# A change to a kernel

A Trainium2 kernel in raw Bass. Each change is traced through the code before it is run; then its result is given, and at the end why.

## The inputs

From the reference program:

~~~python
kernel_name = 'mk_macaron_d2_jaxref_r8_976b0c'
~~~

The reference program's inputs, by name, type and shape:

~~~text
L0_attn_x: float32 [16, 512, 128]
L0_attn_qkv_w: float32 [128, 384]
L0_attn_qkv_b: float32 [384]
L0_attn_proj_w: float32 [128, 128]
L0_attn_proj_b: float32 [128]
L0_ffn_gate_w: float32 [16, 128]
L0_ffn_gate_b: float32 [16]
L0_ffn_We1: float32 [16, 128, 64]
L0_ffn_be1: float32 [16, 64]
L0_ffn_We2: float32 [16, 64, 128]
L0_ffn_be2: float32 [16, 128]
L0_ffn_We3: float32 [16, 128, 64]
L0_ffn_be3: float32 [16, 64]
L0_ffn_ws1: float32 [128, 128]
L0_ffn_bs1: float32 [128]
L0_ffn_ws2: float32 [128, 128]
L0_ffn_bs2: float32 [128]
L0_ffn_ws3: float32 [128, 128]
L0_ffn_bs3: float32 [128]
L1_attn_Wq: float32 [128, 16, 64]
L1_attn_Wk: float32 [128, 16, 64]
L1_attn_Wv: float32 [128, 16, 64]
L1_attn_Wo: float32 [16, 64, 128]
L1_attn_proj: float32 [64, 64]
L1_attn_W1: float32 [128, 512]
L1_attn_b1: float32 [512]
L1_attn_W2: float32 [512, 128]
L1_attn_b2: float32 [128]
L1_attn_ln1_g: float32 [128]
L1_attn_ln1_b: float32 [128]
L1_attn_ln2_g: float32 [128]
L1_attn_ln2_b: float32 [128]
L1_ffn_signatures_raw: float32 [64, 128]
L1_ffn_knot_values: float32 [8]
L1_ffn_temperature: float32 [1]
L1_ffn_compress_w1: float32 [128, 32]
L1_ffn_compress_b1: float32 [32]
L1_ffn_compress_w2: float32 [32, 2]
L1_ffn_compress_b2: float32 [2]
L1_ffn_spline_w1: float32 [64, 2, 16]
L1_ffn_spline_b1: float32 [64, 16]
L1_ffn_spline_w2: float32 [64, 16, 1]
L1_ffn_spline_b2: float32 [64, 1]
L1_ffn_directions: float32 [64, 128]
L1_ffn_norm_gamma: float32 [128]
L1_ffn_norm_beta: float32 [128]
L1_ffn_output_scale: float32 [1]
~~~

## The kernel

This version passes the check below. Parts that the changes do not touch are left out, as marked.

~~~python
from contextlib import ExitStack, contextmanager
from itertools import islice
import numpy as np
import concourse.bass as bass
from concourse import mybir
F32 = mybir.dt.float32
F32R = mybir.dt.float32r
U32 = mybir.dt.uint32
ALU = mybir.AluOpType
ACT = mybir.ActivationFunctionType
AX = mybir.AxisListType.X
P = 128
C = 128
TILES = 4
GROUP = TILES * P
# ... lines 16 to 18 left out
        self.sem, self.n = ctx.semaphore(name), 0
    def at(self, instruction):
        self.n += 1
        instruction.then_inc(self.sem, 1)
        return self.n
def signals(nc, ctx, part, names):
    return [ctx.semaphore(f"{part}_{n}") for n in names.split()]
# ... lines 26 to 31 left out
class Held:
    def __init__(self, nc):
        self.nc, self.semaphores = nc, []
    def semaphore(self, name):
# ... lines 36 to 43 left out
    def ring(self, name, n, shape, dt=F32):
        return [self.sb(f"{name}{i}", shape, dt) for i in range(n)]
    def pairs(self, name, n, shape):
        return [(self.sb(f"{name}h{i}", shape, F32R), self.sb(f"{name}l{i}", shape, F32R)) for i in range(n)]
    def ps(self, name, cols=512):
# ... lines 49 to 51 left out
def group(ap):
    return ap.rearrange("p (t c) -> p t c", t=TILES)
# ... lines 54 to 67 left out
def turn(pe, bank, src, ident, cols=C):
    for t in range(TILES):
        last = pe.transpose(bank[0:cols, t * P:(t + 1) * P], src[:, t, 0:cols], ident[:, :])
    return last
def turn_back(pe, bank, src, ident, rows=C):
    for t in range(TILES):
        last = pe.transpose(bank[:, t * P:t * P + rows], src[0:rows, t * P:(t + 1) * P], ident[0:rows, 0:rows])
# ... lines 75 to 80 left out
    def __init__(self, mem, depth, tag=""):
        self.stats = mem.ring(tag + "stats", depth, [P, TILES, 6])
        self.mv = mem.ring(tag + "mv", depth, [P, TILES, 2])
        self.rstd = mem.ring(tag + "rstd", depth, [P, TILES])
        self.depth = depth
def norm_stats(v, st, nb, i, src, eps, var):
    stats, mv, rstd = nb.stats[i % nb.depth], nb.mv[i % nb.depth], nb.rstd[i % nb.depth]
# ... lines 88 to 94 left out
def norm_root(p, nb, i, K):
    rstd = nb.rstd[i % nb.depth]
    return p.tensor_tensor(rstd[:, :], rstd[:, :], K["minus_half"][:, 0:TILES], ALU.pow)
def norm_apply(v, nb, i, dst, src):
    mv, rstd = nb.mv[i % nb.depth], nb.rstd[i % nb.depth]
    for t in range(TILES):
        last = v.tensor_scalar(dst[:, t, :], src[:, t, :], mv[:, t, 0:1], rstd[:, t:t + 1], ALU.subtract, ALU.mult)
    return last
# ... lines 103 to 108 left out
CHUNKS = EXPERTS * INTER // P + 1
GROUPS4, PER_GROUP = 4, 4
def ffn0_tensors(sb):
    pair = lambda name, shape: (sb(name + "_hi", shape, F32R), sb(name + "_lo", shape, F32R))
# ... lines 113 to 140 left out
        self.st = Steps(nc, ctx, name + "_chain")
def ffn0(nc, S, name, X, W, K, groups, first=0):
    mem = Memory(nc, name)
    ident, st = K["ident"], S.st
    end = first + groups
    nb = NormBuffers(mem, 2)
    xn = mem.ring("xn", 2, [P, GROUP])
    pair = mem.pairs("x", 4, [P, GROUP])
# ... lines 149 to 155 left out
                **{k: mem.sb(f"c{i}_" + k, [P, TILES])[:, :] for k in ("mx", "sum", "best")}} for i in range(2)]
# ... lines 157 to 161 left out
    xg = lambda i: X[:, i - first, :, :]
    def vector(v):
# ... lines 164 to 168 left out
        def normed(i):
# ... lines 170 to 182 left out
            m = st.at(v.tensor_reduce(r["mx"], lg, AX, ALU.max))
# ... lines 184 to 258 left out
        def gated(i, c):
            n = E9(i, c)
            s1, b3 = h1[n % 4], up[(2 * n + 1) % 4]
            dst = hc[n % 4] if c == CHUNKS - 1 else h3[n % 3]
# ... lines 263 to 266 left out
            v.scalar_tensor_tensor(dst[:, :], b3[:, :], W["b13"][:, 1, c:c + 1], s1[:, :], ALU.add, ALU.mult).then_inc(S.gl, 1)
        def weighed(i, c):
# ... lines 269 to 273 left out
            v.tensor_tensor(hc[n % 4][:, :], cwb[:, :], h3[n % 3][:, :], ALU.mult).then_inc(S.hc, 1)
        def added(i):
            v.wait_ge(S.yo, i + 1)
            v.tensor_tensor(xg(i), xg(i), group(misc[:, :]), ALU.add).then_inc(S.add, 1)
# ... lines 278 to 303 left out
    def pool(p):
        for i in range(first, end):
            p.wait_ge(S.var, i + 1)
            norm_root(p, nb, i, K).then_inc(S.rstd, 1)
    def scalar(a):
        def high(i):
            a.wait_ge(S.xT, i + 1)
            if i - 4 >= first:
                a.wait_ge(S.up3, E9(i - 3, 0))
            a.activation(pair[i % 4][0][:, :], misc[:, :], ACT.Copy).then_inc(S.xh, 1)
# ... lines 314 to 318 left out
        def exps(i):
            e = routing[i % 2]["e"]
            a.wait_ge(S.sh, i + 1)
            a.activation(e, e, ACT.Exp).then_inc(S.ex, 1)
# ... lines 323 to 327 left out
        def out(i):
            a.wait_ge(S.acc, i + 1)
            if i - 2 >= first:
                a.wait_ge(S.yo, i - 1)
            a.activation(yT[i % 2][:, :], acc[:, :], ACT.Identity, scale=0.5, bias=W["bs2"][:, :]).then_inc(S.y, 1)
# ... lines 333 to 339 left out
        for i in range(first, end):
            for c in range(CHUNKS):
# ... lines 342 to 345 left out
                a.activation(h1[n % 4][:, :], up[2 * n % 4][:, :], ACT.Silu, bias=W["b13"][:, 0, c:c + 1]).then_inc(S.sil, 1)
# ... lines 347 to 357 left out
    def tensor(pe):
        def turned(i):
            pe.wait_ge(S.xn, i + 1)
# ... lines 361 to 364 left out
            turn(pe, misc, group(xn[i % 2][:, :]), ident).then_inc(S.xT, 1)
        def gate(i):
# ... lines 367 to 369 left out
            pairs3(pe, misc[0:EXPERTS, :], [w[:, :] for w in W["gate"]], [x[:, :] for x in pair[i % 4]]).then_inc(S.lg, 1)
# ... lines 371 to 395 left out
        def down(n):
            i, c = divmod(n, CHUNKS)
# ... lines 398 to 413 left out
        for i in range(first, end):
            x = [p[:, :] for p in pair[i % 4]]
            for c in range(CHUNKS):
# ... lines 417 to 425 left out
                if c < CHUNKS - 1:
# ... lines 427 to 430 left out
                    pe.matmul(cwb[:, :], K["spread"][:, c, :], combT[i % 2][:, :], start=True, stop=True).then_inc(S.cw, 1)
# ... lines 432 to 444 left out
    with nc.Block() as block:
        block.vector(vector)
        block.gpsimd(pool)
        block.scalar(scalar)
        block.tensor(tensor)
    mem.close()
HEADS, HDIM = 16, 8
UNITS = 4
# ... lines 453 to 462 stand in the diff
def attn0(nc, ctx, name, X, A, K, groups):
    mem = Memory(nc, name)
# ... lines 465 to 478 stand in the diff
    qb, kb = mem.ring("q", 3, [P, UNITS, GROUP], F32R), mem.ring("k", 3, [P, UNITS, GROUP], F32R)
    vxb = mem.ring("vx", 3, [P, TILES, HEADS, BLOCK])
# ... lines 481 to 495 stand in the diff
                         ((("t", g - LAG),) if g >= LAG else ()) + ((("s", g + 1),) if g + 1 < total else ())]
    use_number = {use: n for n, use in enumerate(uses)}
    pair = lambda kind, k: banks[use_number[kind, k] % 3]
    def place(k):
        b, n = divmod(k, STEPS)
        return b, n // 8, n % 8 // 2, n % 2 * 2
    def pair_free(pe, kind, k):
        n = use_number[kind, k] - 3
        if n >= 0:
            kind, k = uses[n]
            if kind == "s":
                pe.wait_ge(mx, k + 1)
            else:
                pe.wait_ge(p_, k + 1)
    def uses_of_misc():
        yield from (("x", 0), ("q", 0), ("k", 0), ("v", 0))
        for m in range(groups + 3):
# ... lines 513 to 534 stand in the diff
        n = misc_number[kind, k]
        if n:
            kind, k = misc_uses[n - 1]
            if kind == "x":
                pe.wait_ge(xc, k + 1)
            if kind == "q":
                pe.wait_ge(qr, k + 1)
            if kind == "k":
                pe.wait_ge(kr, k + 1)
            if kind == "v":
                pe.wait_ge(vx, k + 1)
            if kind == "maxima":
                pe.wait_ge(mr, k + 1)
            if kind == "out":
                pe.wait_ge(on, k + 1)
            if kind == "final":
                pe.wait_ge(fc, k + 1)
# ... lines 552 to 572 stand in the diff
            v.wait_ge(s_, k + 1)
            v.tensor_reduce(top[b % 2][:, t, h:h + 2], pair("s", k)[:, :].rearrange("p (h n) -> p h n", h=2), AX, ALU.max).then_inc(mx, 1)
        def maxima(b):
            tp = top[b % 2][:, :, :].rearrange("p t (u j) -> p t j u", u=UNITS)
            rows = mtb[:, :, :].rearrange("p t (j r) -> p t j r", j=4)
# ... lines 578 to 583 stand in the diff
            for t in range(TILES):
                last = v.scalar_tensor_tensor(rows[:, t, :, 1:8:2], tp[:, t, :, :], -1.0, rows[:, t, :, 0:8:2].bitcast(F32), ALU.mult, ALU.subtract)
            last.then_inc(mt, 1)
        def divided(w):
            b, u = divmod(w, UNITS)
            ov = misc[:, :].rearrange("p (t j r) -> p t j r", t=TILES, j=4)
            o = otok[b % 2][:, :].rearrange("p (t h d) -> p t h d", t=TILES, d=HDIM)
            rc = rec[w % 2]
            v.wait_ge(oTT, w + 1)
            if u == 0 and b >= 2:
                v.wait_ge(fT, b - 1)
            m = st.at(v.reciprocal(rc[:, :, :], ov[:, :, :, HDIM]))
            v.wait_ge(st.sem, m)
            v.tensor_tensor(o[:, :, 4 * u:4 * u + 4, :], ov[:, :, :, 0:HDIM], rc[:, :, :].unsqueeze(3).to_broadcast([P, TILES, 4, HDIM]), ALU.mult).then_inc(on, 1)
        def ended(b):
            v.wait_ge(fp, b + 1)
# ... lines 600 to 609 stand in the diff
                if m < groups:
# ... lines 611 to 631 stand in the diff
            if b:
                p.wait_ge(written, 16 * PRODUCTS * b)
            m = gs.at(p.tensor_copy(hi[:, :], raw[:, :]))
            p.wait_ge(gs.sem, m)
            p.tensor_tensor(lo[:, :], raw[:, :], hi[:, :].bitcast(F32), ALU.subtract).then_inc(done, 1)
# ... lines 637 to 677 stand in the diff
                sp.wait_ge(dm[(b - 1) % 3], 64 * ((b - 1) // 3 + 1))
            sp.dma_start(spread_m.rearrange("j r n -> (j r) n"), mrow[b % 2][:, :].bitcast(F32)).then_inc(wm, 16)
            sp.wait_ge(wm, 16 * (b + 1))
            for j in range(4):
                sp.dma_start(qb[b % 3][BLOCK * j + SUMMED:BLOCK * j + SHIFTED, :, :].bitcast(F32), spread_m[j, 0:2 * UNITS, :].rearrange("(u e) n -> e u n", e=2)).then_inc(dm[b % 3], 16)
        operands(0)
        for m in range(groups + 1):
            if m:
                maxima(m - 1)
# ... lines 687 to 699 stand in the diff
                a.wait_ge(vp, b)
            a.activation(xcol[:, :], misc[:, :], ACT.Copy).then_inc(xc, 1)
        def raw_q(b):
            a.wait_ge(qp, b + 1)
            if b:
                a.wait_ge(ql, b)
            a.activation(qraw[:, :], misc[:, :], ACT.Identity, bias=A["bqk"][:, 0:1]).then_inc(qr, 1)
        def raw_k(b):
            a.wait_ge(kp, b + 1)
            if b:
                a.wait_ge(kl, b)
# ... lines 711 to 719 stand in the diff
            if b >= 2:
                a.wait_ge(wm, 16 * (b - 1))
# ... lines 722 to 732 stand in the diff
        def final(b):
            a.wait_ge(fT, b + 1)
# ... lines 735 to 775 stand in the diff
            misc_free(pe, "x", b)
# ... lines 777 to 782 stand in the diff
            pe.matmul(misc[:, :], A["qkv"][:, C:2 * C], xcol[:, :], start=True, stop=True).then_inc(kp, 1)
        def project_v(b):
            misc_free(pe, "v", b)
            for t in range(TILES):
                last = pe.matmul(misc[:, t * P:(t + 1) * P], xcol[:, t * P:(t + 1) * P], A["qkv"][:, 2 * C:3 * C], start=True, stop=True)
            last.then_inc(vp, 1)
# ... lines 789 to 796 stand in the diff
                last = pe.matmul(pair("s", k)[:, (j - j0) * 512:(j - j0 + 1) * 512], qb[b % 3][r, u, t * P:(t + 1) * P], kb[b % 3][r, u, :], start=True, stop=True)
            last.then_inc(s_, 1)
        def again(k):
            b, u, t, j0 = place(k)
            if k % STEPS == 0:
                pe.wait_ge(dm[b % 3], 64 * (b // 3 + 1))
            pair_free(pe, "t", k)
            for j in (j0, j0 + 1):
# ... lines 805 to 820 stand in the diff
            misc_free(pe, "maxima", b)
            for t in range(TILES):
                last = pe.transpose(misc[:, t * P:(t + 1) * P], mtb[:, t, :].bitcast(F32), ident[:, :])
            last.then_inc(mT, 1)
        def out(w):
            pe.wait_ge(oT, w + 1)
            misc_free(pe, "out", w)
            turn_back(pe, misc, oTb[w % 2], ident).then_inc(oTT, 1)
        def final(b):
            pe.wait_ge(on, UNITS * (b + 1))
            misc_free(pe, "final", b)
            turn(pe, misc, group(otok[b % 2][:, :]), ident).then_inc(fT, 1)
        def projected(b):
            pe.wait_ge(fc, b + 1)
            misc_free(pe, "proj", b)
            for t in range(TILES):
                last = pe.matmul(misc[:, t * P:(t + 1) * P], ocol[:, t * P:(t + 1) * P], A["proj"][:, :], start=True, stop=True)
            last.then_inc(fp, 1)
        turned(0)
        project_q(0)
        project_k(0)
        project_v(0)
        scores(0)
        for m in range(groups + 2):
            new, old, now = m + 1 < groups, m >= 2, 1 <= m <= groups
            for n in range(STEPS):
                k = STEPS * m + n - LAG
                if 0 <= k < total:
# ... lines 849 to 878 stand in the diff
        block.gpsimd(pool)
        block.scalar(scalar)
        block.tensor(tensor)
    mem.close()
def constant_tensors(sb):
    return {"ident": sb("ident", [P, P]), "order": sb("order", [P, 16]), "minus_half": sb("minus_half", [P, 16]),
            "spread": sb("spread", [P, CHUNKS - 1, P], F32R)}
def setup0(nc, ctx, d, X, K, W, A, groups):
    mem = Memory(nc, "setup")
    xin, w0, zero, made = signals(nc, ctx, "setup", "xin w0 zero made")
    ready, turned = signals(nc, ctx, "setup", "ready turned")
    st, gs = Steps(nc, ctx, "setup_chain"), Steps(nc, ctx, "setup_pool")
# ... lines 891 to 893 left out
    spread = mem.sb("spread", [P, CHUNKS - 1, P])
    bank = mem.ps("bank")
# ... lines 896 to 901 left out
    def sync(sp):
        def load(out, in_, words=False):
            sp.dma_start(out, in_, allow_slow_non_contiguous=words).then_inc(w0, 16)
# ... lines 905 to 915 left out
        for k, (e, s) in enumerate((("L0_ffn_be1", "L0_ffn_bs1"), ("L0_ffn_be3", "L0_ffn_bs3"))):
# ... lines 917 to 922 left out
        sp.wait_ge(zero, 1)
        load(b2[0:EXPERTS, :], d["L0_ffn_be2"])
        load(b2[EXPERTS:2 * EXPERTS, :], d["L0_ffn_be2"])
    def pool(p):
        def select(ap, **kw):
            p.wait_ge(gs.sem, gs.n)
            gs.at(p.affine_select(out=ap, in_=ap, compare_op=ALU.not_equal, fill=1.0, **kw))
# ... lines 930 to 934 left out
        gs.at(p.memset(spread[:, :, :], 0.0))
        view = spread[:, :, :].rearrange("p c (e i) -> p c e i", e=2)
# ... lines 937 to 940 left out
    def vector(v):
        v.memset(b2[:, :], 0.0).then_inc(zero, 1)
        v.wait_ge(made, 1)
        st.at(v.tensor_copy(K["spread"][:, :, :], spread[:, :, :]))
# ... lines 945 to 949 left out
        st.at(v.tensor_scalar(W["bs2"][:, :], W["bs2"][:, :], 0.5, None, ALU.mult))
# ... lines 951 to 978 left out
TOKENS = 15
def ffn1_tensors(sb):
    pair = lambda name, shape: (sb(name + "_hi", shape, F32R), sb(name + "_lo", shape, F32R))
# ... lines 982 to 992 left out
        self.st = Steps(nc, ctx, name + "_chain")
# ... lines 994 to 1001 left out
def ffn1(nc, S, name, X, V, K, groups):
    mem = Memory(nc, name)
    ident, st = K["ident"], S.st
    quads = groups // QUAD
    steps = FINISH + groups + 2
    nb, nb2 = NormBuffers(mem, 2), NormBuffers(mem, 2, "o")
    nmr, nmr2 = mem.ring("nmr", 2, [P, TILES]), mem.ring("onmr", 2, [P, TILES])
    xn = mem.ring("xn", TOKENS, [P, GROUP])
    pair = mem.pairs("x", 2, [P, GROUP])
# ... lines 1011 to 1022 left out
    obank, pbank = mem.ps("obank"), mem.ps("pbank")
    dbank = [mem.ps(f"dbank{i}") for i in range(2)]
    xg = lambda i: X[:, i, :, :]
# ... lines 1026 to 1028 left out
    def vector(v):
# ... lines 1030 to 1032 left out
        def stats(buffers, i, src, var):
            stats_, mv, rstd = (r[i % 2] for r in (buffers.stats, buffers.mv, buffers.rstd))
# ... lines 1035 to 1042 left out
            v.tensor_scalar(rstd[:, :], mv[:, :, 1], 1e-5, None, ALU.add).then_inc(var, 1)
# ... lines 1044 to 1046 left out
        def scored(t):
            i = t - 1
            if 0 <= i < groups:
                v.wait_ge(S.root, i + 1)
                shifts(nb, nmr, i).then_inc(S.nmr, 1)
                yield
            i = t - 3
            if 0 <= i < groups:
                q, k = divmod(i, QUAD)
                v.wait_ge(S.sc, i + 1)
                v.tensor_scalar(score[q % 2][:, TILES * k:TILES * k + TILES, :], sbank[:, 0:TILES * SCORES].rearrange("p (t s) -> p t s", t=TILES),
                                V["ninv"][:, :], 80.0, ALU.mult, ALU.min).then_inc(S.arg, 1)
                yield
            i = t - 2
            if 0 <= i < groups:
# ... lines 1062 to 1064 left out
                v.tensor_tensor(pair[i % 2][1][:, :], xbank[:, :], pair[i % 2][0][:, :].bitcast(F32), ALU.subtract).then_inc(S.xl, 1)
# ... lines 1066 to 1092 left out
        def picked(q):
# ... lines 1094 to 1117 left out
            for k in range(QUAD):
# ... lines 1119 to 1121 left out
                v.tensor_tensor(oh[:, t, :, :], oc[:, t, :].unsqueeze(3).to_broadcast([P, TILES, 8, 8]),
                                ol[:, t, :].unsqueeze(2).to_broadcast([P, TILES, 8, 8]), ALU.mult).then_inc(S.oh, 1)
                yield
        def splined(q):
# ... lines 1126 to 1128 left out
            v.wait_ge(S.sp, QUAD * (q + 1))
# ... lines 1130 to 1153 left out
            v.tensor_scalar(mag[:, :], mag[:, :], V["scale"][:, 0:1], None, ALU.mult).then_inc(S.spl, 1)
# ... lines 1155 to 1257 left out
    def tensor(pe):
        def pick(bank, i, width, lo):
            o = ohT[i % (2 * QUAD)]
            for t in range(TILES):
                dst = bank[:, t * width:(t + 1) * width]
# ... lines 1263 to 1329 left out
def attn1_tensors(sb):
    pair = lambda name, shape: (sb(name + "_hi", shape, F32R), sb(name + "_lo", shape, F32R))
# ... lines 1332 to 1334 left out
         "ones": sb("tones", [P, P]), "mask": sb("tmask", [P, PAIRS, STRIP]),
# ... lines 1336 to 1340 left out
    mem = Memory(nc, "setup1")
    loaded, zero, turned, copied, made = signals(nc, ctx, "setup1", "loaded zero turned copied made")
    st = Steps(nc, ctx, "setup1_chain")
# ... lines 1344 to 1350 left out
    bank = mem.ps("bank")
# ... lines 1352 to 1356 left out
        at = lambda name, n: par[:, C + PARAM[name]:C + PARAM[name] + n]
# ... lines 1358 to 1487 left out
        last = pairs3(pe, bank[:, cut], [x[:, t * P:(t + 1) * P] for x in pair], [y[:, cut] for y in w])
    return last
def attn1_keys(nc, ctx, name, X, T, K, groups, scratch):
    mem = Memory(nc, name)
    ident, lead, length = K["ident"], 16, 50
    steps = lead * (groups - 1) + length
    (var, rstd, normed, xT, xh, xl, xsum, kd, gd, sqd, top, dg, dd, best, bT, one, wide1, nmax, ex, es, kv, cp, ks, ksd) = signals(nc, ctx, name, "var rstd xn xT xh xl xsum kd gd sq top dg dd best bT one wide nmax ex es kv cp ks ksd")
    out = signals(nc, ctx, name, "out0 out1")
    st, st2 = Steps(nc, ctx, name + "_chain"), Steps(nc, ctx, name + "_pool")
    nb = NormBuffers(mem, 2)
    xn = mem.ring("xn", 3, [P, GROUP])
    pair = mem.pairs("x", 2, [P, GROUP])
# ... lines 1500 to 1506 left out
    kb, gb, cb = mem.ps("k", 1024), mem.ps("g", 1024), mem.ps("c", 1024)
    xg = lambda i: X[:, i, :, :]
# ... lines 1509 to 1652 left out
def attn1_queries(nc, ctx, name, X, T, K, groups, scratch):
    mem = Memory(nc, name)
# ... lines 1655 to 1661 left out
    (oT, oh, ol, up, ng, ps_, ex, hd, f2, ft, fTT, af1, af2) = signals(nc, ctx, name, "oT oh ol up ng pos ex hid dn2 ft fTT af1 af2")
    loaded = signals(nc, ctx, name, "in0 in1")
    st = Steps(nc, ctx, name + "_chain")
    nb0, nb1, nb2 = NormBuffers(mem, 2), NormBuffers(mem, 1, "o"), NormBuffers(mem, 1, "r")
    xn = mem.ring("xn", 3, [P, GROUP])
    pair, pair2 = mem.pairs("x", 2, [P, GROUP]), mem.pairs("y", 1, [P, GROUP])
# ... lines 1668 to 1674 left out
    yT, fT = mem.sb("yT", [P, GROUP]), mem.sb("fT", [P, GROUP])
# ... lines 1676 to 1680 left out
    shift, xeps = mem.sb("shift", [P, 16]), mem.sb("xeps", [P, 16])
# ... lines 1682 to 1684 left out
    xg = lambda i: X[:, i, :, :]
# ... lines 1686 to 1701 left out
    def misc_free(pe, kind, i):
        n = miscn[kind, i, 0] - 1
        if n >= 0:
            kind, i, _ = misc_uses[n]
            if kind == "x":
                pe.wait_ge(xl, i + 1)
            if kind == "b":
                pe.wait_ge(bR, i + 1)
            if kind == "d":
                pe.wait_ge(rc, i + 1)
            if kind == "r":
                pe.wait_ge(rR, i + 1)
            if kind == "y":
                pe.wait_ge(y1, i + 1)
            if kind == "o":
                pe.wait_ge(ol, i + 1)
            if kind == "f":
                pe.wait_ge(y2, i + 1)
# ... lines 1720 to 1728 left out
    def vector(v):
# ... lines 1730 to 1738 left out
        for step in range(steps):
            for i, s in live(step, 0, groups, QSLOTS, QLEAD):
# ... lines 1741 to 1837 left out
                if s == 120:
                    v.wait_ge(af2, i + 1)
                    done = st.at(v.tensor_tensor(xg(i), xg(i), rv, ALU.add))
    def pool(p):
# ... lines 1842 to 1846 left out
        for step in range(steps):
            for i, s in live(step, 0, groups, QSLOTS, QLEAD):
# ... lines 1849 to 1852 left out
                if s == 9:
# ... lines 1854 to 1856 left out
                    p.tensor_scalar(ci[:, :], ci[:, :], shift[:, i:i + 1], xeps[:, i:i + 1], ALU.mult, ALU.add).then_inc(scaled, 1)
                    if i >= 2:
                        p.wait_ge(dT, i - 1)
                    p.tensor_tensor(denb[i % 2][:, :, :], T["mask"][:, :, :], ksum[:, i, :].unsqueeze(2).to_broadcast([P, PAIRS, STRIP]), ALU.mult).then_inc(dn, 1)
# ... lines 1861 to 1872 left out
    def sync(sp):
        for i in range(groups):
            if i >= 2:
                sp.wait_ge(mm, 2 * i - 2)
            sp.dma_start(cin[i % 2][:, :], scratch[i]).then_inc(loaded[i % 2], 16)
    def scalar(a):
# ... lines 1879 to 1881 left out
        for step in range(steps):
            for i, s in live(step, 0, groups, QSLOTS, QLEAD):
                if s == 7:
                    a.wait_ge(xT, i + 1)
                    if i >= 2:
                        a.wait_ge(dd, PAIRS * (i - 1))
                    a.activation(pair[i % 2][0][:, :], misc[:, :], ACT.Copy).then_inc(xh, 1)
                if 11 <= s < 27 and s % 2 == 1:
# ... lines 1890 to 1894 left out
                    a.activation(sq[t % 2][:, side * 512:(side + 1) * 512], wide[(18 * i + 2 * k) % 3][:, :], ACT.Square, scale=0.25).then_inc(sqd, 1)
# ... lines 1896 to 1906 left out
                if 34 <= s < 50 and s % 2 == 0:
# ... lines 1908 to 1912 left out
                    a.activation(qfb[n % 12][:, :], bank_of("dd", i, c)[:, :], ACT.Exp).then_inc(qf, 1)
# ... lines 1914 to 1928 left out
                if s == 91:
                    a.wait_ge(oT, i + 1)
# ... lines 1931 to 1933 left out
                if 96 <= s < 108 and (s - 96) % 3 == 0:
# ... lines 1935 to 1939 left out
                    a.activation(pos[n % 2][:, :], bank_of("up", i, c)[:, :], ACT.Relu, bias=T["b1"][:, c:c + 1]).then_inc(ps_, 1)
                    a.activation(neg[n % 2][:, :], neg[n % 2][:, :], ACT.Exp).then_inc(ex, 1)
                if s == 108:
# ... lines 1943 to 1945 left out
                    a.activation(fT[:, :], facc[:, :], ACT.Identity, bias=T["b2"][:, :]).then_inc(ft, 1)
    def tensor(pe):
# ... lines 1948 to 1957 left out
        for step in range(steps):
            for i, s in live(step, 0, groups, QSLOTS, QLEAD):
                x = pair[i % 2]
                if s == 6:
                    pe.wait_ge(norm0, i + 1)
                    misc_free(pe, "x", i)
                    turn(pe, misc, group(xn[i % 3][:, :]), ident).then_inc(xT, 1)
                if 10 <= s < 26 and s % 2 == 0:
# ... lines 1966 to 1972 left out
                    pairs3(pe, wide[n % 3][:, :], tile, [w[:, cut] for w in T["wq"]]).then_inc(qd, 1)
# ... lines 1974 to 1989 left out
                if 33 <= s < 49 and s % 2 == 1:
# ... lines 1991 to 1995 left out
                    pe.matmul(bank[:, :], K["spread"][:, c, :], bTb[:, :], start=False, stop=True).then_inc(dd, 1)
# ... lines 1997 to 2003 left out
                if s == 55:
                    pe.wait_ge(dT, i + 1)
                    misc_free(pe, "d", i)
                    turn(pe, misc, group(denT[:, :]), ident).then_inc(dTT, 1)
                if s == 59:
                    pe.wait_ge(rs, i + 1)
                    misc_free(pe, "r", i)
                    rows(bpr).then_inc(rT, 1)
                if 61 <= s < 77 and s % 2 == 1:
# ... lines 2013 to 2016 left out
                    pe.matmul(bank_of("div", i, c)[:, :], K["spread"][:, 2 * (c % 4) + c // 4, :], rTb[:, :], start=True, stop=True).then_inc(sp_, 1)
# ... lines 2018 to 2025 left out
                if s == 79:
                    pe.wait_ge(yt, i + 1)
                    misc_free(pe, "y", i)
                    turn_back(pe, misc, yT, ident).then_inc(yTT, 1)
                if s == 90:
                    pe.wait_ge(af1, i + 1)
                    misc_free(pe, "o", i)
                    turn(pe, misc, group(y1b[i % 2][:, :]), ident).then_inc(oT, 1)
# ... lines 2034 to 2046 left out
                if s == 109:
                    pe.wait_ge(ft, i + 1)
                    misc_free(pe, "f", i)
                    turn_back(pe, misc, fT, ident).then_inc(fTT, 1)
# ... lines 2051 to 2057 left out
def macaron(nc, d, out, groups):
    with ExitStack() as ctx:
        keep = lambda name, shape, dt=F32: ctx.enter_context(nc.sbuf_tensor(name, shape, dt))
        X = keep("X", [P, groups, TILES, C])
        K = constant_tensors(keep)
        scratch = nc.dram_tensor("context", [16, P, WIDE], F32, kind="Internal").ap()
# ... lines 2064 to 2089 left out
        stored = ctx.enter_context(nc.semaphore("stored"))
        def sync(sp):
            for g in range(0, groups, 2):
                n = min(2, groups - g)
                sp.dma_start(out[g:g + n].rearrange("b (p t) c -> p b (t c)", p=P),
                             X[:, g:g + n, :, :].rearrange("p b t c -> p b (t c)")).then_inc(stored, 16)
            sp.wait_ge(stored, 16 * ((groups + 1) // 2))
# ... lines 2097 to 2100 left out
         "L0_ffn_We3", "L0_ffn_be3", "L0_ffn_ws1", "L0_ffn_bs1", "L0_ffn_ws2", "L0_ffn_bs2",
         "L0_ffn_ws3", "L0_ffn_bs3", "L1_attn_Wq", "L1_attn_Wk", "L1_attn_Wv", "L1_attn_Wo",
         "L1_attn_proj", "L1_attn_W1", "L1_attn_b1", "L1_attn_W2", "L1_attn_b2", "L1_attn_ln1_g",
         "L1_attn_ln1_b", "L1_attn_ln2_g", "L1_attn_ln2_b", "L1_ffn_signatures_raw",
         "L1_ffn_knot_values", "L1_ffn_temperature", "L1_ffn_compress_w1", "L1_ffn_compress_b1",
         "L1_ffn_compress_w2", "L1_ffn_compress_b2", "L1_ffn_spline_w1", "L1_ffn_spline_b1",
         "L1_ffn_spline_w2", "L1_ffn_spline_b2", "L1_ffn_directions", "L1_ffn_norm_gamma",
         "L1_ffn_norm_beta", "L1_ffn_output_scale"]
SPREAD = ("L0_attn_qkv_w", "L0_attn_qkv_b")
# ... lines 2110 to 2117 stand in the diff
    nc = bacc.Bacc("TRN2", target_bir_lowering=False, num_devices=1)
    arrays, dram = {}, {}
    for name in NAMES:
        arrays[name] = np.ascontiguousarray(spread_heads(inputs[name]) if name in SPREAD else inputs[name])
        dram[name] = nc.dram_tensor(name, arrays[name].shape, F32, kind="ExternalInput").ap()
    shape = arrays["L0_attn_x"].shape
    out = nc.dram_tensor("out", shape, F32, kind="ExternalOutput").ap()
    macaron(nc, dram, out, shape[0])
    result = run_bass_kernel_spmd(nc, [arrays], core_ids=[0])
    return result.results[0]["out"]
~~~

## The check

Each version is built for the chip and then run in the instruction-level simulator with its race detector on. The run must end, and the outputs must be finite and agree with the reference within bounds. A version can fail by a data race, a semaphore race, a deadlock, NaN or inf, wrong values, a read of memory that it has not written, or a refusal by the build. The simulator fills memory that was never written with NaN and refuses most reads of bytes that still belong to an earlier tile.

## Change 1, to the kernel above

~~~diff
--- before.py
+++ after.py
@@ -453,10 +453,11 @@
 BLOCK = P // 4
 PRODUCTS = 3
 STEPS = 32
-LAG = STEPS + 14
+LAG = STEPS + 10
 SUMMED = PRODUCTS * HDIM
 SHIFTED = SUMMED + 2
-WEIGH = 3
+HALF = 256
+WEIGHED = {4: ((0, 0),), 5: ((0, 1),), 6: ((1, 0),), 7: ((1, 1),), 8: ((2, 0),), 9: ((2, 1), (3, 0)), 10: ((3, 1),)}
 def attn0_tensors(sb):
     return {"qkv": sb("aqkv", [P, 3 * C]), "proj": sb("aproj", [P, C]), "bqk": sb("abqk", [P, 2]),
             "pb": sb("apb", [P, C])}
@@ -465,14 +466,13 @@
     ident = K["ident"]
     scale = float(HDIM) ** -0.5
     total = STEPS * groups
-    (var, root, nmr, normed, biased, xT, xc, qp, kp, qr, kr, ql, kl, vp, vx, s_, mx, mt, mT, mr, t_, p_, w_, oT, oTT, on,
-     fT, fc, fp, done) = signals(nc, ctx, name, "var root nmr normed biased xT xc qp kp qr kr ql kl vp vx s mx mt mT mr t p w oT oTT"
+    (var, root, normed, biased, xT, xc, qp, kp, qr, kr, ql, kl, vp, vx, s_, mx, mt, mT, mr, t_, p_, w_, oT, oTT, on,
+     fT, fc, fp, done) = signals(nc, ctx, name, "var root normed biased xT xc qp kp qr kr ql kl vp vx s mx mt mT mr t p w oT oTT"
                                  " on fT fc fp done")
     dq, dk, dm = [signals(nc, ctx, name, f"{n}0 {n}1 {n}2") for n in ("dq", "dk", "dm")]
-    wq, wk, wm = signals(nc, ctx, name, "wq wk wm")
+    wq, wk, wm, ones, fill = signals(nc, ctx, name, "wq wk wm ones fill")
     st, zeroed, gs = Steps(nc, ctx, name + "_chain"), Steps(nc, ctx, name + "_zero"), Steps(nc, ctx, name + "_pool")
     nb = NormBuffers(mem, 2)
-    shift = mem.ring("nmr", 2, [P, TILES])
     xn, xcol = mem.sb("xn", [P, GROUP]), mem.sb("xcol", [P, GROUP])
     qraw, kraw = mem.sb("qraw", [P, GROUP]), mem.sb("kraw", [P, GROUP])
     qhb, qlb, khb, klb = [mem.sb(n, [P, GROUP], F32R) for n in ("qhi", "qlo", "khi", "klo")]
@@ -481,15 +481,15 @@
     top = mem.ring("mx", 2, [P, TILES, HEADS])
     mtb = mem.sb("mt", [P, TILES, P], F32R)
     mrow = mem.ring("mrow", 2, [P, GROUP], F32R)
-    pt = mem.ring("pt", 6, [P, 2, GROUP])
+    pt = mem.ring("pt", 8, [P, 2, GROUP])
     oTb = mem.ring("oT", 2, [P, GROUP])
     rec = mem.ring("rec", 2, [P, TILES, 4])
     otok = mem.ring("otok", 2, [P, GROUP])
     ocol = mem.sb("ocol", [P, GROUP])
     banks = [mem.ps(f"pair{i}", 1024) for i in range(3)]
     misc, obank = mem.ps("misc"), mem.ps("o")
-    spread_q = nc.dram_tensor(name + "_spread_q", [4, SUMMED, UNITS * GROUP], F32, kind="Internal").ap()
-    spread_k = nc.dram_tensor(name + "_spread_k", [4, SUMMED, UNITS * GROUP], F32, kind="Internal").ap()
+    spread_q = nc.dram_tensor(name + "_spread_q", [4, BLOCK, UNITS * GROUP], F32, kind="Internal").ap()
+    spread_k = nc.dram_tensor(name + "_spread_k", [4, BLOCK, UNITS * GROUP], F32, kind="Internal").ap()
     spread_m = nc.dram_tensor(name + "_spread_m", [4, BLOCK, GROUP], F32, kind="Internal").ap()
     xg = lambda b: X[:, b, :, :]
     uses = [("s", 0)] + [use for g in range(total + LAG) for use in
@@ -513,22 +513,23 @@
             new, old, now = m + 1 < groups, 2 <= m < groups + 2, 1 <= m <= groups
             if now:
                 yield "maxima", m - 1
-            if old:
-                yield "out", UNITS * (m - 2) + 1
             if new:
                 yield "x", m + 1
-                yield "q", m + 1
             if old:
                 yield "out", UNITS * (m - 2) + 2
             if new:
+                yield "q", m + 1
                 yield "k", m + 1
+            if old:
+                yield "out", UNITS * (m - 2) + 3
+            if new:
                 yield "v", m + 1
             if old:
-                yield "out", UNITS * (m - 2) + 3
                 yield "final", m - 2
                 yield "proj", m - 2
             if now:
                 yield "out", UNITS * (m - 1)
+                yield "out", UNITS * (m - 1) + 1
     misc_uses = list(uses_of_misc())
     misc_number = {use: n for n, use in enumerate(misc_uses)}
     def misc_free(pe, kind, k):
@@ -552,21 +553,8 @@
             if kind == "proj":
                 pe.wait_ge(done, k + 1)
     def vector(v):
-        for z in kb:
-            zeroed.at(v.memset(z[:, :, :].bitcast(F32), 1.0))
-        zeroed.at(v.memset(mtb[:, :, :].bitcast(F32), 0.0))
-        for z in vxb:
-            m = st.at(v.memset(z[:, :, :, :], 0.0))
-            v.wait_ge(st.sem, m)
-            zeroed.at(v.memset(z[:, :, :, HDIM:HDIM + 1], 1.0))
-        v.wait_ge(zeroed.sem, 7)
         def sums(b):
             norm_stats(v, st, nb, b, xg(b), 1e-5, var)
-        def shifted(b):
-            v.wait_ge(root, b + 1)
-            if b >= 2:
-                v.wait_ge(normed, b - 1)
-            v.scalar_tensor_tensor(shift[b % 2][:, :], nb.mv[b % 2][:, :, 0], -1.0, nb.rstd[b % 2][:, :], ALU.mult, ALU.mult).then_inc(nmr, 1)
         def maxed(k):
             b, u, t, j = place(k)
             h = 4 * u + j
@@ -578,6 +566,8 @@
             v.wait_ge(mx, STEPS * (b + 1))
             if b:
                 v.wait_ge(mT, b)
+            else:
+                v.wait_ge(zeroed.sem, 4)
             for t in range(TILES):
                 m = st.at(v.tensor_scalar(rows[:, t, :, 0:8:2], tp[:, t, :, :], -1.0, None, ALU.mult))
             v.wait_ge(st.sem, m)
@@ -600,10 +590,15 @@
             v.wait_ge(biased, b + 1)
             v.tensor_tensor(xg(b), xg(b), group(misc[:, :]), ALU.add).then_inc(done, 1)
         sums(0)
-        shifted(0)
-        if groups > 1:
-            sums(1)
-            shifted(1)
+        v.memset(pt[0][:, :, :], 1.0).then_inc(ones, 1)
+        for i, z in enumerate(vxb):
+            m = st.at(v.memset(z[:, :, :, :], 0.0))
+            v.wait_ge(st.sem, m)
+            zeroed.at(v.memset(z[:, :, :, HDIM:HDIM + 1], 1.0))
+            if i == 0:
+                zeroed.at(v.memset(mtb[:, :, :].bitcast(F32), 0.0))
+                if groups > 1:
+                    sums(1)
         for m in range(groups + 2):
             old, now = m >= 2, 1 <= m <= groups
             for n in range(STEPS):
@@ -611,21 +606,18 @@
                     maxed(STEPS * m + n)
                 if n == 0 and now:
                     maxima(m - 1)
-                if n == 6 and old:
-                    divided(UNITS * (m - 2) + 1)
-                if n == 14 and old:
+                if n == 8 and old:
                     divided(UNITS * (m - 2) + 2)
-                if n == 22 and old:
+                if n == 16 and old:
                     divided(UNITS * (m - 2) + 3)
-                if n == 26 and old:
+                if n == 24 and old:
                     ended(m - 2)
-                if n == 28 and now:
+                if n == 26 and now:
                     divided(UNITS * (m - 1))
-                if m + 2 < groups:
-                    if n == 28:
-                        sums(m + 2)
-                    if n == 30:
-                        shifted(m + 2)
+                if n == 28 and m + 2 < groups:
+                    sums(m + 2)
+                if n == 31 and now:
+                    divided(UNITS * (m - 1) + 1)
     def pool(p):
         def parts(raw, hi, lo, ready, written, done, b):
             p.wait_ge(ready, b + 1)
@@ -637,41 +629,41 @@
         def spread(b):
             parts(qraw, qhb, qlb, qr, wq, ql, b)
             parts(kraw, khb, klb, kr, wk, kl, b)
-        def start(b):
+        def normal(b):
             p.wait_ge(var, b + 1)
             norm_root(p, nb, b, K).then_inc(root, 1)
-        def bias(b):
+            p.wait_ge(root, b + 1)
+            if b:
+                p.wait_ge(xT, b)
+            norm_apply(p, nb, b, group(xn[:, :]), xg(b)).then_inc(normed, 1)
             p.wait_ge(normed, b + 1)
             p.tensor_tensor(xg(b), xg(b), A["pb"][:, :].unsqueeze(1).to_broadcast([P, TILES, C]), ALU.add).then_inc(biased, 1)
-        start(0)
-        bias(0)
-        spread(0)
-        for b in range(1, groups):
-            start(b)
-            bias(b)
+        for b in range(groups):
+            normal(b)
             spread(b)
     def sync(sp):
-        sp.wait_ge(zeroed.sem, 7)
+        sp.wait_ge(ones, 1)
+        for spread in (spread_q, spread_k):
+            sp.dma_start(spread[:, SUMMED:BLOCK, :].rearrange("j r (h n) -> j (r h) n", h=2), pt[0][0:2 * BLOCK, :, :].rearrange("p h n -> p (h n)")).then_inc(fill, 16)
+        sp.wait_ge(fill, 32)
         def write(dst, parts, written):
             for p, src in enumerate(parts):
-                sp.dma_start(dst[:, p * HDIM:(p + 1) * HDIM, :].rearrange("j (r o) (u n) -> j (r o u) n", o=1, u=UNITS), src[:, :].bitcast(F32)).then_inc(written, 16)
+                sp.dma_start(dst[:, p * HDIM:(p + 1) * HDIM, :].rearrange("j r (u n) -> (r u) j n", u=UNITS), src[:, :].bitcast(F32)).then_inc(written, 16)
         def operands(b):
             sp.wait_ge(ql, b + 1)
             if b:
-                sp.wait_ge(dq[(b - 1) % 3], 64 * ((b - 1) // 3 + 1))
+                sp.wait_ge(dq[(b - 1) % 3], 16 * ((b - 1) // 3 + 1))
             write(spread_q, (qhb, qhb, qlb), wq)
             sp.wait_ge(wq, 16 * PRODUCTS * (b + 1))
             if b >= 3:
                 sp.wait_ge(t_, STEPS * (b - 2))
-            for j in range(4):
-                sp.dma_start(qb[b % 3][BLOCK * j:BLOCK * j + SUMMED, :, :].bitcast(F32).rearrange("p u n -> p (u n)"), spread_q[j]).then_inc(dq[b % 3], 16)
+            sp.dma_start(qb[b % 3][:, :, :].bitcast(F32).rearrange("p u n -> p (u n)"), spread_q.rearrange("j r n -> (j r) n")).then_inc(dq[b % 3], 16)
             sp.wait_ge(kl, b + 1)
             if b:
-                sp.wait_ge(dk[(b - 1) % 3], 64 * ((b - 1) // 3 + 1))
+                sp.wait_ge(dk[(b - 1) % 3], 16 * ((b - 1) // 3 + 1))
             write(spread_k, (khb, klb, khb), wk)
             sp.wait_ge(wk, 16 * PRODUCTS * (b + 1))
-            for j in range(4):
-                sp.dma_start(kb[b % 3][BLOCK * j:BLOCK * j + SUMMED, :, :].bitcast(F32).rearrange("p u n -> p (u n)"), spread_k[j]).then_inc(dk[b % 3], 16)
+            sp.dma_start(kb[b % 3][:, :, :].bitcast(F32).rearrange("p u n -> p (u n)"), spread_k.rearrange("j r n -> (j r) n")).then_inc(dk[b % 3], 16)
         def maxima(b):
             sp.wait_ge(mr, b + 1)
             if b:
@@ -687,13 +679,6 @@
             if m + 1 < groups:
                 operands(m + 1)
     def scalar(a):
-        def normal(b):
-            a.wait_ge(nmr, b + 1)
-            if b:
-                a.wait_ge(xT, b)
-            for t in range(TILES):
-                last = a.activation(group(xn[:, :])[:, t, :], xg(b)[:, t, :], ACT.Identity, scale=nb.rstd[b % 2][:, t:t + 1], bias=shift[b % 2][:, t:t + 1])
-            last.then_inc(normed, 1)
         def columns(b):
             a.wait_ge(xT, b + 1)
             if b:
@@ -711,9 +696,10 @@
             a.activation(kraw[:, :], misc[:, :], ACT.Identity, bias=A["bqk"][:, 1:2]).then_inc(kr, 1)
         def values(b):
             a.wait_ge(vp, b + 1)
-            a.wait_ge(zeroed.sem, 7)
+            if b < 3:
+                a.wait_ge(zeroed.sem, (1, 3, 4)[b])
             if b >= 3:
-                a.wait_ge(w_, UNITS * TILES * (b - 2))
+                a.wait_ge(w_, 2 * UNITS * TILES * (b - 2))
             a.activation(vxb[b % 3][:, :, :, 0:HDIM], misc[:, :].rearrange("p (t h d) -> p t h d", t=TILES, d=HDIM), ACT.Copy).then_inc(vx, 1)
         def rows(b):
             a.wait_ge(mT, b + 1)
@@ -722,11 +708,13 @@
             a.activation(mrow[b % 2][:, :], misc[:, :], ACT.Copy).then_inc(mr, 1)
         def exps(k):
             a.wait_ge(t_, k + 1)
-            if k >= 6:
-                a.wait_ge(w_, (k - 6) // 2 + 1)
-            a.activation(pt[k % 6][:, :, :].rearrange("p h n -> p (h n)"), pair("t", k)[:, :], ACT.Exp, scale=scale).then_inc(p_, 1)
+            if k >= 8:
+                a.wait_ge(w_, 2 * ((k - 8) // 2 + 1))
+            if k == 0:
+                a.wait_ge(fill, 32)
+            a.activation(pt[k % 8][:, :, :].rearrange("p h n -> p (h n)"), pair("t", k)[:, :], ACT.Exp, scale=scale).then_inc(p_, 1)
         def out(w):
-            a.wait_ge(w_, TILES * (w + 1))
+            a.wait_ge(w_, 2 * TILES * (w + 1))
             if w >= 2:
                 a.wait_ge(oTT, w - 1)
             a.activation(oTb[w % 2][:, :], obank[:, :], ACT.Copy).then_inc(oT, 1)
@@ -735,41 +723,36 @@
             if b:
                 a.wait_ge(fp, b)
             a.activation(ocol[:, :], misc[:, :], ACT.Copy).then_inc(fc, 1)
-        normal(0)
         columns(0)
         raw_q(0)
         raw_k(0)
         values(0)
-        if groups > 1:
-            normal(1)
         for m in range(groups + 2):
             new, old, now = m + 1 < groups, m >= 2, 1 <= m <= groups
             for n in range(STEPS):
                 k = STEPS * m + n - LAG
                 if 0 <= k < total:
                     exps(k)
-                if n == 1 and old:
-                    out(UNITS * (m - 2) + 1)
-                if n == 4 and now:
+                if n == 3 and now:
                     rows(m - 1)
-                if n == 8 and new:
+                if n == 5 and old:
+                    out(UNITS * (m - 2) + 2)
+                if n == 6 and new:
                     columns(m + 1)
-                if n == 9 and old:
-                    out(UNITS * (m - 2) + 2)
                 if n == 10 and new:
                     raw_q(m + 1)
-                if n == 16 and new:
+                if n == 13 and old:
+                    out(UNITS * (m - 2) + 3)
+                if n == 14 and new:
                     raw_k(m + 1)
-                if n == 17 and old:
-                    out(UNITS * (m - 2) + 3)
-                if n == 20 and new:
+                if n == 18 and new:
                     values(m + 1)
-                if n == 24 and old:
+                if n == 21 and now:
+                    out(UNITS * (m - 1))
+                if n == 22 and old:
                     final(m - 2)
-                if n == 25 and now:
-                    out(UNITS * (m - 1))
-                if n == 31 and m + 2 < groups:
-                    normal(m + 2)
+                if n == 29 and now:
+                    out(UNITS * (m - 1) + 1)
     def tensor(pe):
         def turned(b):
             pe.wait_ge(normed, b + 1)
@@ -777,6 +760,7 @@
             turn(pe, misc, group(xn[:, :]), ident).then_inc(xT, 1)
         def project_q(b):
             pe.wait_ge(xc, b + 1)
+            misc_free(pe, "q", b)
             pe.matmul(misc[:, :], A["qkv"][:, 0:C], xcol[:, :], start=True, stop=True).then_inc(qp, 1)
         def project_k(b):
             misc_free(pe, "k", b)
@@ -789,8 +773,8 @@
         def scores(k):
             b, u, t, j0 = place(k)
             if k % STEPS == 0:
-                pe.wait_ge(dq[b % 3], 64 * (b // 3 + 1))
-                pe.wait_ge(dk[b % 3], 64 * (b // 3 + 1))
+                pe.wait_ge(dq[b % 3], 16 * (b // 3 + 1))
+                pe.wait_ge(dk[b % 3], 16 * (b // 3 + 1))
             pair_free(pe, "s", k)
             for j in (j0, j0 + 1):
                 r = slice(BLOCK * j, BLOCK * j + SUMMED)
@@ -805,16 +789,16 @@
                 r = slice(BLOCK * j, BLOCK * j + SHIFTED)
                 last = pe.matmul(pair("t", k)[:, (j - j0) * 512:(j - j0 + 1) * 512], kb[b % 3][r, u, t * P:(t + 1) * P], qb[b % 3][r, u, :], start=True, stop=True)
             last.then_inc(t_, 1)
-        def weigh(g):
-            w, t = divmod(g, TILES)
+        def weigh(w, t, h):
             b, u = divmod(w, UNITS)
+            g, cols = TILES * w + t, slice(h * HALF, (h + 1) * HALF)
             pe.wait_ge(p_, 2 * g + 2)
-            if t == 0 and w:
+            if t == 0 and h == 0 and w:
                 pe.wait_ge(oT, w)
-            if u == 0 and t == 0:
+            if u == 0 and t == 0 and h == 0:
                 pe.wait_ge(vx, b + 1)
             for j in range(4):
-                last = pe.matmul(obank[j * BLOCK:(j + 1) * BLOCK, :], vxb[b % 3][:, t, 4 * u + j, :], pt[(2 * g + j // 2) % 6][:, j % 2, :], start=t == 0, stop=t == TILES - 1)
+                last = pe.matmul(obank[j * BLOCK:(j + 1) * BLOCK, cols], vxb[b % 3][:, t, 4 * u + j, :], pt[(2 * g + j // 2) % 8][:, j % 2, cols], start=(t, h) == (0, 0), stop=(t, h) == (TILES - 1, 1))
             last.then_inc(w_, 1)
         def maxima(b):
             pe.wait_ge(mt, b + 1)
@@ -849,30 +833,32 @@
                     again(k)
                 if STEPS * m + n + 1 < total:
                     scores(STEPS * m + n + 1)
-                if k >= 1 + WEIGH and (k - 1 - WEIGH) % 2 == 0 and (k - 1 - WEIGH) // 2 < total // 2:
-                    weigh((k - 1 - WEIGH) // 2)
-                if n == 3 and now:
+                for w in (k // 8 - 1, k // 8):
+                    if 0 <= w < UNITS * groups:
+                        for t, h in WEIGHED.get(k - 8 * w, ()):
+                            weigh(w, t, h)
+                if n == 2 and now:
                     maxima(m - 1)
-                if n == 5 and old:
-                    out(UNITS * (m - 2) + 1)
-                if n == 7 and new:
+                if n == 5 and new:
                     turned(m + 1)
+                if n == 7 and old:
+                    out(UNITS * (m - 2) + 2)
                 if n == 9 and new:
                     project_q(m + 1)
-                if n == 13 and old:
-                    out(UNITS * (m - 2) + 2)
-                if n == 15 and new:
+                if n == 13 and new:
                     project_k(m + 1)
-                if n == 19 and new:
+                if n == 15 and old:
+                    out(UNITS * (m - 2) + 3)
+                if n == 17 and new:
                     project_v(m + 1)
                 if n == 21 and old:
-                    out(UNITS * (m - 2) + 3)
+                    final(m - 2)
                 if n == 23 and old:
-                    final(m - 2)
-                if n == 25 and old:
                     projected(m - 2)
-                if n == 27 and now:
+                if n == 25 and now:
                     out(UNITS * (m - 1))
+                if n == 30 and now:
+                    out(UNITS * (m - 1) + 1)
     with nc.Block() as block:
         block.sync(sync)
         block.vector(vector)
@@ -2110,8 +2096,8 @@
 def spread_heads(w):
     w = np.asarray(w)
     lead, C = w.shape[:-1], w.shape[-1] // 3
-    qk = w[..., :2 * C].reshape(*lead, 2, UNITS, 4, HDIM)
-    return np.concatenate([np.moveaxis(qk, -3, -1).reshape(*lead, 2 * C), w[..., 2 * C:]], axis=-1)
+    qk = w[..., :2 * C].reshape(*lead, 2, HEADS, HDIM)
+    return np.concatenate([np.moveaxis(qk, -1, -2).reshape(*lead, 2 * C), w[..., 2 * C:]], axis=-1)
 def kernel(**inputs):
     import concourse.bacc as bacc
     from concourse.bass_utils import run_bass_kernel_spmd
~~~

### Trace

1. Hunks, in order.
- Constants: `LAG` 46→42; `HALF` and the `WEIGHED` schedule are new.
- Signals: `nmr` removed, `ones` and `fill` added; the `shift` ring removed.
- `pt` ring 6→8 (8 KiB more per partition). `spread_q` and `spread_k` get 32 rows per j instead of 24.
- `uses_of_misc` is reordered.
- Vector: the `kb` memsets go, the other memsets move, `shifted` goes, `divided`/`ended` move.
- Pool: normalisation moves here (`normal`).
- Sync: a fill of the scratch, a new write layout, one load each of `qb` and `kb`.
- Scalar: `normal` removed; waits on `zeroed`, `w_` and `fill`; new slots.
- Tensor: `misc_free` for q, `dq`/`dk` counts of 16, halved `weigh`, new slots.
- `spread_heads` permutes differently.

2. Do the weight order and the new write agree? Host columns are now d*16+head. With head = 4u+j, row = 16d+4u+j. The write target `"j r (u n) -> (r u) j n"` is [32,4,512]: r has step 2048 and u step 512, so they merge. Walking it gives 4(4r+u)+j = 16r+4u+j, the same row. The old target was [4,32,512] against the same [128,512] source, so a differing shape of equal size is already used. The bias goes through `spread_heads` too. Closed.

3. Who writes `kb` rows 24 and 25, read by `again`, now that the memsets are gone? `pt[0]` is set to 1.0 and raises `ones`; sync waits `ones` 1, then copies [64,1024] into `spread[:, SUMMED:BLOCK, :]`, 4*16 rows of 1024, for both scratches. `sp.wait_ge(fill, 32)` needs both DMAs in full. The load of all 128 rows then carries the ones into `kb`. Product writes touch rows 0..23 only. Closed.

4. The `qb` load now also writes rows 24–25, where `maxima(b)` puts the shift. Can the load land later? `maxima` waits `mr` b+1. That comes from `mT`, `mt`, `mx` 32(b+1) and `s_`, and scores(32b) waits `dq[b % 3]` 16*(b//3+1). One load of 16 per b in each slot: b=0 gives 16, b=3 gives 32. The load precedes the shift. Reload at b=3 waits `t_` 32, after every `again` of block 0, which itself waited `dm`. `kb` reloads behind the same wait. The scratch rewrite waits the previous load's full count. Closed.

5. `pt[0]` is read by the fill DMAs; exps(0) waits `fill` 32, so neither overwrite nor read overlaps. In the ring of 8, exps(k) replaces k-8, last read by weigh g=(k-8)//2 with h=1, whose count is 2g+2, exactly the wait. For k=8: `w_` 2; k=14: g=3, `w_` 8.

6. Could those waits deadlock? For each w, weigh runs at k-8w = 4,5,6,7,8,9,9,10, in order (0,0)…(3,1). exps(8w+8) needs count 8w+2, issued at 8w+5; exps(8w+14) needs 8w+8, issued at 8w+10. In turn weigh t=3 at 8w+9 needs `p_` 8w+8, already issued work. Weigh of w+1 starts at 8w+12 and waits `oT` w+1. With k=32m+n-42, the last weigh of w=4(m-2)+2 falls at n=4, ACT copies at n=5, and the next weigh starts at n=6. The others end at n=12, 20 and 28, with copies at 13, 21 and 29. The final w ends at k=32G+2, inside the loop, whose last k is 32G+21. Closed.

7. Accumulation in halves: `start=(t, h) == (0, 0)` only. Per quadrant j that start clears the written-bits of the whole 2 KiB bank, as the Trainium skill's PSUM page says of `first_mm`. So (0,1) on columns 256–511 finds clear bits and overwrites. Later t add. The columns are disjoint and the next w starts again with a clear, after `oT`. `stop` is set on the second half only; the same page says `last_mm` has no observable effect. The group ends in `w_` 8(w+1), which ACT waits. No fault follows.

8. The `misc` list against PE order in a middle m: list maxima, x, out+2, q, k, out+3, v, final, proj, out(4(m-1)), out(4(m-1)+1). PE slots are 2, 5, 7, 9, 13, 15, 17, 21, 23, 25, 30: the same. Consumers are mr ACT 3; xc ACT 6; on V 8; qr ACT 10; kr ACT 14; on V 16; vx ACT 18; fc ACT 22; done V 24; on V 26; on V 31. Each is in an earlier slot than the next PE use. V at n=8 first needs scores issued at PE n=7, also earlier. At m=0 the list is x, q, k, v; q waits `xc`. At m=1 `out` 0 follows v and waits `vx`. At m=G+1 out+2 follows the previous out+1, done at V 31. Closed.

9. Banks of pairs: at PE step g, again(g-42) waits `mx` of g-1 and scores(g+1) waits `p_` of g-43. Both come from earlier slots. again(32b) falls at m=b+1, n=10 and waits `dm`; the shift starts from ACT rows at n=3, and sync reaches `maxima` after operands(b+1), whose K part comes from ACT n=14 of the previous m. No cycle.

10. Pool `normal`: `root` is waited before the apply, `normed` before the bias overwrites `xg(b)`, and `xn` is guarded by `xT` b. Operands are SBUF only. Pool tensor_scalar with two column scalars stands in attn1_queries. Is `nb` overwritten too early by sums(m+2) at n=28? Vector has passed maxed(32m), which follows scores(m), `dq`, `ql` and so Pool's spread(m), after normal(m). sums(1) uses the other slot. Turned(m+1) at n=5 needs normed(m+1), after spread(m), already done for scores(m). Closed.

11. `zeroed` counts: vxb0 gives 1, mtb 2, vxb1 3, vxb2 4. Waits (1,3,4) and 4 for `mtb` match; Vector is strict FIFO, so counts climb in order. `values` at b>=3 waits 32(b-2), with 8 per w and 32 per block. `out` waits 8(w+1).

12. Space: the visible attn0 buffers are near 137 KiB, `X` up to 32 KiB if there are 16 groups. What else is held is left out, so the total cannot be formed. Growth is 8 KiB.

13. No certain fault is found. The riskiest new access is the half-bank accumulation, closed by the start at (0,0) clearing the full bank per quadrant; next is the load over rows 24–25, closed by the `dq` wait in scores ahead of `mr`. Residual risk lies in unseen space and in the builder's view of the write. The forecast is a pass.

Verdict before the run: it passes the check (chance of passing: 84 in 100).

### Result

The version passed the check. It also gave the right result on a Trainium2 chip.

## Why change 1 passed

A near version failed with a data race:

~~~text
PsumBankConflict: PSUM bank conflict (core 0): PE WRITE(att0_misc) and the earlier DVE READ(att0_misc) both use PSUM bank 6, partitions 0-31, and nothing orders them: the earlier instruction is DVE instruction #1306 and engine PE is only synchronized with DVE instructions through #1304.
Prior Instruction I-6307 : DVE TensorTensor wait:S[att0_chain]>=46 out=[dt.float32@att0_otok0_set+64:[[512, 128], [128, 4], [1, 32]]] in=[dt.float32@att0_misc_set:[[512, 128], [32, 16], [1, 8]], dt.float32@att0_rec0_set:[[16, 128], [1, 16], [0, 8]]] op=AluOpType.mult  update:S[att0_on]++1
[cut]
~~~

From that version to this one:

~~~diff
--- before.py
+++ after.py
@@ -761,4 +761,5 @@
         def project_q(b):
             pe.wait_ge(xc, b + 1)
+            misc_free(pe, "q", b)
             pe.matmul(misc[:, :], A["qkv"][:, 0:C], xcol[:, :], start=True, stop=True).then_inc(qp, 1)
         def project_k(b):
~~~

The easiest place to break was the single PSUM tile `misc`. Before the change, `"x"` and `"q"` were neighbours in `uses_of_misc`, so `pe.wait_ge(xc, b + 1)` in `project_q` already covered the previous user. The new order puts `"out", UNITS * (m - 2) + 2` between them. PE transposes at n == 7, Vector reads in `divided` at n == 8, and PE projects q at n == 9. `xc` comes from the ACT copy at n == 6, so it says nothing about that read.

The added `misc_free(pe, "q", b)` looks up the previous use and waits `on` to k + 1, here 4(m-2)+3.

The near version lacks only that line. Its message shows a PE write to `att0_misc` against a DVE TensorTensor that updates `att0_on`. The output offset 64 in `att0_otok0` is 32u with u = 2, which is exactly `out` number 2 of a block. The PE instruction is not printed; it is likely the q matmul. The rule comes from the message (same bank and partitions with nothing ordering them) and from the Trainium skill's PSUM page, which asks for a semaphore guard by bank and quadrant.

The trace in hindsight. The forecast was right. Step 8 decided it: it recounted the `misc` list against the PE slots, placed `on` V 8 between PE 7 and PE 9, and the order holds. It showed that the waits can be met, but it did not say that `xc` alone no longer guards q, nor quote `misc_free(pe, "q", b)`. Step 13 ranked the half-bank accumulation and the row 24–25 load as riskiest instead.

Step 12 rested on left-out lines; the build settles the space doubt and the doubt over the write's shape in step 13. The simulator pass and the correct chip result agree with steps 3, 4 and 7.

To carry over. When a change reorders the users of one shared PSUM tile, recheck every user that relied on a neighbour's semaphore instead of the tile's own free-wait: its new predecessor may be read by another engine.
